# Edge-gated graph network layer with normalised node outputs

A Trainium2 kernel in raw Bass, and a series of changes to it. Each change is traced through the code, then its result is given.

The kernel first builds a DRAM `table` holding, for each node, its projection by `W1` beside its `x` row: TensorE projects groups of nodes into rotating `ps_group` banks, ScalarE copies them out, and DMAs store them. It then walks the edges in batches of `BT` tiles, four batches to a chunk, with a window of `P` destination nodes for each chunk. The Pool queue gathers source rows, for `HELD` chosen batches straight from `x` into `held_x` and for the others from `table` into an `RB`-deep ring in `gath`. TensorE selects the destination side with one-hot matmuls, VectorE and ScalarE form the sigmoid gate, TensorE sums the scaled rows into `ps_sum`, and VectorE normalises each window for the store. Explicit semaphores order the engines and DMAs, and a flag computed on the chip selects a general path when the windows do not fit the edges.

## The inputs

The reference program's inputs, by name, type and shape:

~~~text
x: float32 [12500, 128]
src: int32 [412500]
dst: int32 [412500]
L0_gnn_W1: float32 [128, 128]
L0_gnn_b1: float32 [128]
L0_gnn_W2: float32 [128, 1]
L0_gnn_b2: float32 [1]
L0_gnn_W4: float32 [128, 128]
L0_gnn_b4: float32 [128]
~~~

## The kernel

This version passes the check below. Parts that the changes do not touch are left out, as marked.

~~~python
import concourse.bass as bass
from concourse import mybir
from contextlib import ExitStack
FP32 = mybir.dt.float32
BF16 = mybir.dt.bfloat16
I32 = mybir.dt.int32
ALU = mybir.AluOpType
ACT = mybir.ActivationFunctionType
AX = mybir.AxisListType
P = 128
F = 128
EPS = 1e-5
ROUND = 12582912.0
BT = 7
NB = 4
K = BT * NB
CHUNK = K * P
BATCH = BT * P
NEAR = 42
WK = 3 * NEAR
SW = F + 2
RB = 6
SLOTS = 4
DB = 2
HELD = 22
EARLY = 3
PAIRS = (BT + 1) // 2
STEPS = 4
GT = 4
COLS = 8
BANKS = 7
STAGES = 4
GU = 4
ZR = 10
class Sizes:
    def __init__(self, nodes, edges):
        self.nodes, self.edges = nodes, edges
        self.chunks = edges // CHUNK
        self.batches = self.chunks * NB
        left = edges - self.chunks * CHUNK
        assert 0 < left <= BATCH
        self.left = left
        self.full_tiles = edges // P
        self.last_rows = edges - self.full_tiles * P
        assert 0 < self.last_rows < P
        self.tiles = self.full_tiles + 1
        self.tail_tiles = self.tiles - self.chunks * K
        self.last_base = nodes - P
        self.gp = max(n for n in range(1, P) if edges % (n * GU) == 0 and nodes % (n * GU) == 0)
        self.edge_turns = edges // (self.gp * GU)
        self.node_tiles = nodes // self.gp
        self.tp = max(n for n in range(1, P + 1) if nodes % (n * GT) == 0)
        self.each = nodes // self.tp
        self.groups = self.each // GT
        self.held = [(h + 1) * self.batches // (HELD + 1) for h in range(HELD)]
        assert min(b - a for a, b in zip([0] + self.held, self.held)) > PAIRS * STEPS and self.groups > 16
class Chain:
    def __init__(self, eng, sem, before):
        self.eng, self.sem, self.count = eng, sem, before
    def __call__(self, ins):
        ins.then_inc(self.sem, 1)
        self.count = self.count + 1
        self.eng.wait_ge(self.sem, self.count)
def wait(eng, sem, value):
    if value > 0:
        eng.wait_ge(sem, value)
def build(nc, x, src, dst, W1, b1, W2, b2, W4, b4, x_cols, x_turned, src_tiles, dst_tiles, firsts, out):
    z = Sizes(x.shape[0], src.shape[0])
    with ExitStack() as ctx:
        def sb(name, shape, dt=FP32):
            return ctx.enter_context(nc.sbuf_tensor(name, shape, dt))
        def ps(name, shape, dt=FP32):
            return ctx.enter_context(nc.psum_tensor(name, shape, dt))
        def sem(name):
            return ctx.enter_context(nc.semaphore(name))
        def sems(name, n):
            return [sem(f"{name}{i}") for i in range(n)]
        acc = nc.dram_tensor("acc", (z.nodes + P, F + 1), FP32, kind="Internal").ap()
        table = nc.dram_tensor("table", (z.nodes, 2 * F), FP32, kind="Internal").ap()
        parts_of = nc.dram_tensor("parts_of", (SLOTS, 3 * P, F), BF16, kind="Internal").ap()
# ... lines 81 to 103 left out
        bad = sb("bad", [P, 1])
        arena = sb("arena", [P, RB * BT * 2 * F])
        gath = arena[:, :].rearrange("p (t f) -> p t f", f=2 * F)
        held_x = sb("held_x", [P, HELD * BT, F])
        held_u = sb("held_u", [P, BT, F])
        held_xT = sb("held_xT", [P, 2, P])
# ... lines 110 to 140 left out
        def in_arena(n):
            lo = taken[0]
            taken[0] = lo + n
            assert taken[0] <= RB * BT * 2 * F
            return arena[:, lo:lo + n]
        dst_at = in_arena(z.tiles).bitcast(I32)
        first_i = in_arena(z.batches + 1).bitcast(I32)
# ... lines 148 to 183 left out
        def ps_wgt(g):
            lo = (g % 2) * BT
            return ps_log[:, lo:lo + tiles_of(g)]
        const_in = sem("const_in")
        w_in = sem("w_in")
        iota_done = sem("iota_done")
        const_chain = sem("const_chain")
        const_done = sem("const_done")
        src_in = sems("src_in", EARLY + 1)
        dst_in = sem("dst_in")
        first_in = sem("first_in")
        base_chain = sem("base_chain")
        base_ready = sem("base_ready")
        rel_ready = sem("rel_ready")
        col_placed = sem("col_placed")
        group_in = sems("group_in", COLS)
        turned = sem("turned")
        turn_copied = sem("turn_copied")
        table_out = sems("table_out", STAGES)
        window_in = sems("window_in", 3)
        win_ready = sem("win_ready")
        own_ready = sem("own_ready")
        win_read = sem("win_read")
        high_ready = sem("high_ready")
        rest_ready = sem("rest_ready")
        mid_ready = sem("mid_ready")
        low_ready = sem("low_ready")
        parts_out = sems("parts_out", 2)
        parts_in = sems("parts_in", 2 * NB)
        rows_of_dst_in = sems("rows_of_dst_in", 2)
        held_in = sem("held_in")
        heldT_ready = sem("heldT_ready")
        heldT_copied = sem("heldT_copied")
        held_u_ready = sem("held_u_ready")
        held_u_copied = sem("held_u_copied")
        x_copied = sem("x_copied")
        gathered = sems("gathered", RB)
        away_ready = sem("away_ready")
        hot_ready = sem("hot_ready")
        z_ready = sem("z_ready")
        z_read = sem("z_read")
        relu_ready = sem("relu_ready")
        logit_ready = sem("logit_ready")
        wgt_ready = sem("wgt_ready")
        wgt_col_ready = sem("wgt_col_ready")
        hot_en_ready = sem("hot_en_ready")
        scaled = sem("scaled")
        summed = sem("summed")
        sums_out = sem("sums_out")
        carry_ready = sem("carry_ready")
        rows_chain = sem("rows_chain")
        rows_done = sem("rows_done")
        norm_chain = sem("norm_chain")
        y_ready = sem("y_ready")
        y_out = sems("y_out", 2)
        judge_chain = sem("judge_chain")
        judged = sem("judged")
        total_ready = sem("total_ready")
        flag_chain = sem("flag_chain")
        flag_ready = sem("flag_ready")
        sp_gate = sem("sp_gate")
        act_gate = sem("act_gate")
        pool_gate = sem("pool_gate")
        dve_gate = sem("dve_gate")
        g_clear = sem("g_clear")
        g_cleared = sem("g_cleared")
        g_tile = sem("g_tile")
        g_ids_in = sems("g_ids_in", GU)
        g_x_in = sems("g_x_in", GU)
        g_added = sems("g_added", GU)
        g_node_in = sems("g_node_in", GU)
        g_node_out = sems("g_node_out", GU)
        (g_theta_ready, g_thetaT_ready, g_thetaT_copied, g_hid_ready, g_relu_ready, g_logit_ready,
         g_wgt_ready, g_terms_ready, g_dst_ready, g_spread, g_same_ready, g_to_ready, g_sum_ready,
         g_rows_ready, g_xT_ready, g_xT_copied, g_lin_ready, g_y_ready, g_chain, gn_chain) = [
            sem(name) for name in (
                "g_theta_ready", "g_thetaT_ready", "g_thetaT_copied", "g_hid_ready", "g_relu_ready",
                "g_logit_ready", "g_wgt_ready", "g_terms_ready", "g_dst_ready", "g_spread",
                "g_same_ready", "g_to_ready", "g_sum_ready", "g_rows_ready", "g_xT_ready",
                "g_xT_copied", "g_lin_ready", "g_y_ready", "g_chain", "gn_chain")]
        last_chunk = z.chunks - 1
        all_batches = z.batches + 1
        first_tiles = RB * BT
        def chunk_of(g):
            return min(g // NB, last_chunk)
        def chunk_and_place(g):
            return chunk_of(g), g - chunk_of(g) * NB
        def end_of(c):
            return all_batches if c == last_chunk else (c + 1) * NB
        def tiles_of(g):
            return z.tail_tiles if g == z.batches else BT
        held_no = {g: h for h, g in enumerate(z.held)}
        ringed = [g for g in range(all_batches) if g not in held_no]
        place = {g: n for n, g in enumerate(ringed)}
        def slot_of(g):
            return (place[g] % RB) * BT
        def landed(g):
            return 16 * (BT * (place[g] // RB) + tiles_of(g))
        def held_step(g):
            for h, at in enumerate(z.held):
                n = g - (z.held[h - 1] + 1 if h else 0)
                if g < at:
                    return (h, n // STEPS, n % STEPS) if 0 <= n < PAIRS * STEPS else None
            return None
        def pair(q):
            return range(2 * q, min(BT, 2 * q + 2))
        def wait_for_table(eng):
            for s in range(STAGES):
                eng.wait_ge(table_out[s], 16 * len(range(s, z.groups, STAGES)))
            eng.wait_ge(x_copied, 16 * z.groups)
        def by_chunk(a, k):
            return a[:, 0:z.chunks * k].rearrange("p (c k) -> p c k", k=k)
        def by_batch(a):
            return a[:, 0:z.chunks * K].rearrange("p (c k) -> p c k", k=BT)
        def spread_over(a, n, k):
            return a[:, 0:n].rearrange("p (c a) -> p c a", a=1).to_broadcast([P, n, k])
        def place_bases(dve):
            v = nc.vector
            link = Chain(dve, base_chain, 0)
            dve.wait_ge(first_in, 16)
            n, c = z.batches, z.chunks
            link(v.tensor_scalar(base_i[:, :], by_chunk(first_i, NB)[:, :, 0], z.last_base, None, ALU.min))
            v.tensor_tensor(by_chunk(near_off, NB), by_chunk(first_i, NB), spread_over(base_i, c, NB), ALU.subtract)
            link(v.tensor_tensor(near_off[:, n:n + 1], first_i[:, n:n + 1], base_i[:, c - 1:c], ALU.subtract))
            link(v.tensor_scalar(near_off[:, :], near_off[:, :], 0.0, float(P - NEAR), ALU.max, ALU.min))
            link(v.tensor_scalar(near_row[:, :], near_off[:, :], 3.0, None, ALU.mult))
            v.tensor_copy(base_f[:, :], base_i[:, :]).then_inc(base_ready, 1)
            dve.wait_ge(base_ready, 1)
# ... lines 312 to 315 left out
        def place_rel(dve):
            v = nc.vector
            dve.wait_ge(dst_in, 16)
            lo = z.chunks * K
            v.tensor_tensor(by_chunk(rel, K), by_chunk(dst_at, K), spread_over(base_i, z.chunks, K), ALU.subtract)
            v.tensor_tensor(rel[:, lo:z.tiles], dst_at[:, lo:z.tiles],
                            base_i[:, last_chunk:z.chunks].to_broadcast([P, z.tiles - lo]), ALU.subtract)\
                .then_inc(rel_ready, 1)
            dve.wait_ge(rel_ready, 1)
        def in_table(a, k):
            return a.rearrange("(p i) f -> p i f", i=z.each)[:, k * GT:(k + 1) * GT, :]
        def load_group(sp, k):
            s = k % COLS
            sp.dma_start(group_cols[:, s, :, :], x_turned[:, k * GT:(k + 1) * GT, :]).then_inc(group_in[s], 16)
        def copy_x(sp, k):
            each = z.nodes // z.groups
            sp.dma_start(table[k * each:(k + 1) * each, F:2 * F], x[k * each:(k + 1) * each, :]).then_inc(x_copied, 16)
        def project_group(pe, k):
            s, bank = k % COLS, ps_group[k % BANKS]
            pe.wait_ge(group_in[s], 16 * (k // COLS + 1))
            wait(pe, turn_copied, k - BANKS + 1)
            for t in range(GT):
                last = nc.tensor.matmul(bank[0:z.tp, t, :], group_cols[:, s, t, :], w14[:, 0:F],
                                        start=True, stop=True)
            last.then_inc(turned, 1)
        def copy_group(act, k):
            s = k % STAGES
            act.wait_ge(turned, k + 1)
            wait(act, table_out[s], 16 * (k // STAGES))
            act.sem_inc(act_gate, 1)
            nc.scalar.copy(group_u[0:z.tp, s, :, :], ps_group[k % BANKS][0:z.tp, :, :]).then_inc(turn_copied, 1)
            act.wait_ge(turn_copied, k + 1)
            act.dma_start(in_table(table, k)[:, :, 0:F], group_u[0:z.tp, s, :, :]).then_inc(table_out[s], 16)
        def turn_held(pe, h, q):
            pe.wait_ge(held_in, 16 * BT * HELD)
            wait(pe, held_u_copied, h * PAIRS + q)
            for t, e in enumerate(pair(q)):
                last = nc.tensor.transpose(ps_hid[:, t * P:(t + 1) * P], held_x[:, h * BT + e, :], ident[:, :])
            last.then_inc(heldT_ready, 1)
        def copy_heldT(act, h, q):
            n = len(pair(q))
            act.wait_ge(heldT_ready, h * PAIRS + q + 1)
            wait(act, held_u_ready, h * PAIRS + q)
            nc.scalar.copy(held_xT[:, 0:n, :], ps_hid[:, 0:n * P].rearrange("p (t e) -> p t e", e=P))\
                .then_inc(heldT_copied, 1)
        def project_held(pe, h, q):
            pe.wait_ge(heldT_copied, h * PAIRS + q + 1)
            for t, e in enumerate(pair(q)):
                last = nc.tensor.matmul(ps_hid[:, (2 + t) * P:(3 + t) * P], held_xT[:, t, :], w14[:, 0:F],
                                        start=True, stop=True)
            last.then_inc(held_u_ready, 1)
        def copy_held(act, h, q):
            n = len(pair(q))
            act.wait_ge(held_u_ready, h * PAIRS + q + 1)
            if h:
                act.wait_ge(z_read, z.held[h - 1] + 1)
            nc.scalar.copy(held_u[:, 2 * q:2 * q + n, :],
                           ps_hid[:, 2 * P:(2 + n) * P].rearrange("p (t f) -> p t f", f=F)).then_inc(held_u_copied, 1)
        def load_parts(sp, g):
            buf = g % (2 * NB)
            row = sp.value_load(near_row[0:1, g:g + 1], min_val=0, max_val=3 * (P - NEAR))
            sp.dma_start(parts[0:WK, buf, :], parts_of[chunk_of(g) % SLOTS, bass.ds(row, WK), :])\
                .then_inc(parts_in[buf], 16)
        def store_parts(sp, c):
            sp.wait_ge(low_ready, c + 1)
            sp.sem_inc(sp_gate, 1)
            sp.dma_start(parts_of[c % SLOTS, :, :].rearrange("(p m) f -> p m f", m=3), stage[:, c % 2, :, :])\
                .then_inc(parts_out[c % 2], 16)
            sp.wait_ge(parts_out[c % 2], 16 * (c // 2 + 1))
            sp.sem_inc(sp_gate, 1)
            for g in range(c * NB, end_of(c)):
                load_parts(sp, g)
        def load_window(sp, c):
            base = sp.value_load(base_i[0:1, c:c + 1], min_val=0, max_val=z.last_base)
            sp.dma_start(winT[:, c % 2, :], x_cols[:, bass.ds(base, P)]).then_inc(window_in[c % 3], 16)
            sp.dma_start(window[:, c % 3, :], x[bass.ds(base, P), :]).then_inc(window_in[c % 3], 16)
        def store_result(sp, c):
            sp.wait_ge(y_ready, c + 1)
            if c:
                sp.wait_ge(y_out[(c - 1) % 2], 16 * ((c - 1) // 2 + 1))
            sp.sem_inc(sp_gate, 1)
            base = sp.value_load(base_i[0:1, c:c + 1], min_val=0, max_val=z.last_base)
            sp.dma_start(out[bass.ds(base, P), :], yout[:, c % 2, :]).then_inc(y_out[c % 2], 16)
        def load_src(sp, lo, hi, to):
            sp.dma_start(src_at[:, lo:hi], src_tiles[:, lo:hi]).then_inc(to, 16)
        def windows_sync(sp):
            for h in range(EARLY):
                load_src(sp, z.held[h] * BT, z.held[h] * BT + BT, src_in[h])
            sp.dma_start(first_i[:, :], firsts.rearrange("(a b) -> a b", a=1).to_broadcast([P, all_batches]))\
                .then_inc(first_in, 16)
            for to, what in ((w14[:, 0:F], W1), (w14[:, F:2 * F], W4)):
                sp.dma_start(to, what).then_inc(w_in, 16)
            for k in range(COLS):
                load_group(sp, k)
            for h in range(EARLY + 1):
                lo = z.held[h - 1] * BT + BT if h else 0
                load_src(sp, lo, z.held[h] * BT if h < EARLY else z.tiles, src_in[EARLY])
            for to, what in ((w2[:, :], W2),
                             (b1_rows[:, :], b1.rearrange("(a o) -> a o", a=1).to_broadcast([P, F])),
                             (b4_rows[:, :], b4.rearrange("(a o) -> a o", a=1).to_broadcast([P, F])),
                             (w2_rows[:, :], W2.rearrange("f a -> a f").to_broadcast([P, F])),
                             (b1_col[:, :], b1.rearrange("(p a) -> p a", a=1)),
                             (b2_col[:, :], b2.rearrange("(a o) -> a o", a=1).to_broadcast([P, 1]))):
                sp.dma_start(to, what).then_inc(const_in, 16)
            sp.dma_start(dst_at[:, :], dst_tiles).then_inc(dst_in, 16)
            sp.wait_ge(base_ready, 1)
            sp.sem_inc(sp_gate, 1)
            load_window(sp, 0)
            for k in range(z.groups):
                copy_x(sp, k)
                if k + COLS < z.groups:
                    sp.wait_ge(turned, k + 1)
                    sp.sem_inc(sp_gate, 1)
                    load_group(sp, k + COLS)
            store_parts(sp, 0)
            for c in range(last_chunk + 1):
                if c < last_chunk:
                    wait(sp, rows_done, c - 1)
                    wait(sp, win_ready, c)
                    sp.sem_inc(sp_gate, 1)
                    load_window(sp, c + 1)
                    store_parts(sp, c + 1)
                if c:
                    store_result(sp, c - 1)
            store_result(sp, last_chunk)
            for q in range(2):
                sp.wait_ge(y_out[q], 16 * len(range(q, last_chunk + 1, 2)))
            sp.sem_inc(sp_gate, 1)
        def windows_gpsimd(pool):
            for h, g in enumerate(z.held):
                if h <= EARLY:
                    pool.wait_ge(src_in[h], 16 if h < EARLY else 16 * (EARLY + 1))
                    pool.sem_inc(pool_gate, 1)
                for t in range(BT):
                    ids = bass.IndirectOffsetOnAxis(ap=src_at[:, g * BT + t:g * BT + t + 1], axis=0)
                    nc.gpsimd.indirect_dma_start(held_x[:, h * BT + t, :], None, x, ids).then_inc(held_in, 16)
            wait_for_table(pool)
            pool.wait_ge(judged, 1)
            pool.sem_inc(pool_gate, 1)
            for n, g in enumerate(ringed):
                if n >= RB:
                    pool.wait_ge(scaled, ringed[n - RB] + 1)
                    pool.sem_inc(pool_gate, 1)
                if n >= 3:
                    pool.wait_ge(z_ready, ringed[n - 3] + 1)
                    pool.sem_inc(pool_gate, 1)
                for t in range(tiles_of(g)):
                    ids = bass.IndirectOffsetOnAxis(ap=src_at[:, g * BT + t:g * BT + t + 1], axis=0)
                    nc.gpsimd.indirect_dma_start(gath[:, slot_of(g) + t, :], None, table, ids)\
                        .then_inc(gathered[place[g] % RB], 16)
        def windows_tensor(pe):
            def own_side(g):
                b, buf = g % 2, g % (2 * NB)
                wait(pe, relu_ready, g - 1)
                pe.wait_ge(parts_in[buf], 16 * (g // (2 * NB) + 1))
                pe.wait_ge(hot_ready, g + 1)
                for t in range(tiles_of(g)):
                    last = nc.tensor.matmul(ps_z[b][:, t, :], hot_ne[0:WK, b, t * P:(t + 1) * P],
                                            parts[0:WK, buf, :], start=True, stop=True)
                last.then_inc(z_ready, 1)
            def carry(c):
                pe.wait_ge(carry_ready, c)
                pe.wait_ge(sums_out, c)
                nc.tensor.matmul(ps_sum[:, 0:SW], carry_sel[:, c % 2, :], sums[:, :], start=True, stop=False)
            def add_up(g):
                b = g % 2
                stop = g + 1 == end_of(chunk_of(g))
                pe.wait_ge(hot_en_ready, g + 1)
                pe.wait_ge(scaled, g + 1)
                pe.wait_ge(wgt_col_ready, g + 1)
                for t in range(tiles_of(g)):
                    last = nc.tensor.matmul(ps_sum[:, 0:SW], hot_en[:, b, t, :], scaled_x[:, b, t, :],
                                            start=(g == 0 and t == 0), stop=(stop and t == tiles_of(g) - 1))
                last.then_inc(summed, 1)
            def project_window(c):
                pe.wait_ge(window_in[c % 3], 32 * (c // 3 + 1))
                wait(pe, win_read, c)
                nc.tensor.matmul(ps_win[:, 0:2 * F], winT[:, c % 2, :], w14[:, :], start=True, stop=True)\
                    .then_inc(win_ready, 1)
            pe.wait_ge(w_in, 16 * 2)
            for k in range(z.groups):
                project_group(pe, k)
                if k == z.groups // 2:
                    pe.wait_ge(col_placed, 1)
                    project_window(0)
            pe.wait_ge(turn_copied, z.groups)
            check_tensor(pe)
            own_side(0)
            for g in range(all_batches):
                c, j = chunk_and_place(g)
                if g + 1 < all_batches:
                    own_side(g + 1)
                if j == 0 and c < last_chunk:
                    pe.wait_ge(hot_en_ready, g + 1)
                    project_window(c + 1)
                if j == 0 and c:
                    carry(c)
                add_up(g)
                if held_step(g):
                    h, q, step_no = held_step(g)
                    if step_no == 0:
                        turn_held(pe, h, q)
                    if step_no == 2:
                        project_held(pe, h, q)
        def windows_scalar(act):
            def load_dst_rows(p):
                lo, hi = p * DB * BATCH, min(z.edges, (p + 1) * DB * BATCH)
                nc.scalar.dma_start(dst_rows[0:WK, p % 2, 0:hi - lo],
                                    dst[lo:hi].rearrange("(a e) -> a e", a=1).to_broadcast([WK, hi - lo]))\
                    .then_inc(rows_of_dst_in[p % 2], 16)
            def distance(g):
                b, p, lo = g % 2, g // DB, g % DB * BATCH
                n = tiles_of(g) * P if g < z.batches else z.left
                wait(act, hot_ready, g - 1)
                act.wait_ge(rows_of_dst_in[p % 2], 16 * (p // 2 + 1))
                nc.scalar.activation(away[0:WK, b, 0:n], dst_rows[0:WK, p % 2, lo:lo + n], ACT.Abs,
                                     bias=neg_ids[0:WK, g:g + 1]).then_inc(away_ready, 1)
            def one_hot(g):
                b = g % 2
                n = tiles_of(g) * P if g < z.batches else z.left
                wait(act, z_ready, g - 1)
                act.wait_ge(away_ready, g + 1)
                nc.scalar.activation(hot_ne[0:WK, b, 0:n], away[0:WK, b, 0:n], ACT.Relu, bias=ones_col[0:WK, :],
                                     scale=-1.0).then_inc(hot_ready, 1)
            def gate(g):
                b, n = g % 2, tiles_of(g)
                wait(act, summed, g - 1)
                act.wait_ge(logit_ready, g + 1)
                nc.scalar.activation(ps_wgt(g), logit[:, b, 0:n], ACT.Sigmoid, bias=b2_col[:, :])\
                    .then_inc(wgt_ready, 1)
                nc.scalar.activation(scaled_x[:, b, 0:n, F], logit[:, b, 0:n], ACT.Sigmoid, bias=b2_col[:, :])\
                    .then_inc(wgt_col_ready, 1)
            def high(c):
                act.wait_ge(own_ready, c + 1)
                wait(act, parts_out[c % 2], 16 * (c // 2))
                nc.scalar.copy(stage[:, c % 2, 0, :], own[:, :]).then_inc(high_ready, 1)
            def mid(c):
                act.wait_ge(rest_ready, c + 1)
                nc.scalar.copy(stage[:, c % 2, 1, :], rest[:, :]).then_inc(mid_ready, 1)
# ... lines 555 to 585 left out
                        copy_held(act, h, q)
        def inverse_root(link):
            v = nc.vector
            link(v.tensor_scalar(var[:, :], mv[:, 1:2], EPS, None, ALU.add))
            v.tensor_scalar(neg_half[:, :], var[:, :], -0.5, None, ALU.mult)
            link(v.tensor_scalar(bits[:, :], var[:, :].bitcast(I32), 1, None, ALU.logical_shift_right))
            link(v.tensor_scalar(rstd[:, :].bitcast(I32), bits[:, :], -1.0, float(0x5F3759DF), ALU.mult, ALU.add))
            for _ in range(3):
                link(v.scalar_tensor_tensor(square[:, :], rstd[:, :], rstd[:, :], neg_half[:, :],
                                            ALU.mult, ALU.mult))
                link(v.scalar_tensor_tensor(rstd[:, :], square[:, :], 1.5, rstd[:, :], ALU.add, ALU.mult))
        ROWS, NORM = 4, 9
        def windows_vector(dve):
            v = nc.vector
            def difference(g):
                b, n = g % 2, tiles_of(g)
                dve.wait_ge(z_ready, g + 1)
                if g in held_no:
                    dve.wait_ge(held_u_copied, (held_no[g] + 1) * PAIRS)
                    u = held_u[:, 0:n, :]
                else:
                    dve.wait_ge(gathered[place[g] % RB], landed(g))
                    u = gath[:, slot_of(g):slot_of(g) + n, 0:F]
                v.tensor_tensor(ps_z[b][:, 0:n, :], ps_z[b][:, 0:n, :], u, ALU.subtract).then_inc(z_read, 1)
                dve.wait_ge(z_read, g + 1)
            def weigh(g):
                b, n = g % 2, tiles_of(g)
                wait(dve, logit_ready, g)
                v.scalar_tensor_tensor(diff[:, 0:n, :], ps_z[b][:, 0:n, :], 0.0,
                                       w2_rows[:, :].rearrange("p (a f) -> p a f", a=1).to_broadcast([P, n, F]),
                                       ALU.max, ALU.mult).then_inc(relu_ready, 1)
            def add_logit(g):
                b, n = g % 2, tiles_of(g)
                wait(dve, wgt_col_ready, g - 1)
                dve.wait_ge(relu_ready, g + 1)
                v.tensor_reduce(logit[:, b, 0:n], diff[:, 0:n, :], AX.X, ALU.add).then_inc(logit_ready, 1)
            def one_hot_rows(g):
                b, n, lo = g % 2, tiles_of(g), g * BT
                wait(dve, summed, g - 1)
                v.tensor_tensor(hot_en[:, b, 0:n, :],
                                ps_col.rearrange("p (a n) -> p a n", a=1).to_broadcast([P, n, P]),
                                rel[:, lo:lo + n].rearrange("p (t a) -> p t a", a=1).to_broadcast([P, n, P]),
                                ALU.is_equal).then_inc(hot_en_ready, 1)
            def scale_rows(g):
                b, n = g % 2, tiles_of(g)
                rows = held_x[:, held_no[g] * BT:held_no[g] * BT + n, :] if g in held_no else \
                    gath[:, slot_of(g):slot_of(g) + n, F:2 * F]
                dve.wait_ge(wgt_ready, g + 1)
                v.tensor_tensor(scaled_x[:, b, 0:n, 0:F], rows,
                                ps_wgt(g).rearrange("p (t a) -> p t a", a=1).to_broadcast([P, n, F]), ALU.mult)\
                    .then_inc(scaled, 1)
            def take_sums(c):
                dve.wait_ge(summed, end_of(c))
                v.tensor_copy(sums[:, :], ps_sum[:, 0:SW]).then_inc(sums_out, 1)
            def take_window(c):
                dve.wait_ge(win_ready, c + 1)
                wait(dve, low_ready, c)
                v.tensor_tensor(own[:, :], ps_win[:, 0:F], b1_rows[:, :], ALU.add).then_inc(own_ready, 1)
                wait(dve, rows_done, c - 2)
                v.tensor_tensor(lin[:, c % 3, :], ps_win[:, F:2 * F], b4_rows[:, :], ALU.add).then_inc(win_read, 1)
            def take_high(c):
                dve.wait_ge(high_ready, c + 1)
                v.tensor_tensor(rest[:, :], own[:, :], stage[:, c % 2, 0, :], ALU.subtract).then_inc(rest_ready, 1)
            def low(c):
                dve.wait_ge(mid_ready, c + 1)
                v.tensor_tensor(stage[:, c % 2, 2, :], rest[:, :], stage[:, c % 2, 1, :], ALU.subtract)\
                    .then_inc(low_ready, 1)
            def select_carry(c):
                v.tensor_scalar(carry_sel[:, c % 2, :], col_minus_row[:, :], step[:, c:c + 1], None,
                                ALU.is_equal).then_inc(carry_ready, 1)
            def finish_rows(c):
                link = Chain(dve, rows_chain, c * ROWS)
                dve.wait_ge(sums_out, c + 1)
                dve.wait_ge(win_read, c + 1)
                link(v.tensor_scalar(sw1[:, :], sums[:, F:F + 1], 1.0, None, ALU.add))
                link(v.scalar_tensor_tensor(mix[:, :], window[:, c % 3, :], sw1[:, :],
                                            sums[:, 0:F], ALU.mult, ALU.subtract))
                v.scalar_tensor_tensor(y[:, :], lin[:, c % 3, :], sums[:, F + 1:F + 2],
                                       mix[:, :], ALU.mult, ALU.add).then_inc(rows_done, 1)
                dve.wait_ge(rows_done, c + 1)
                link(v.bn_stats(stats[:, :], y[:, :]))
                dve.sem_inc(dve_gate, 1)
                link(v.bn_aggr(mv[:, :], stats[:, :]))
            def normalise(c):
                link = Chain(dve, norm_chain, c * NORM)
                inverse_root(link)
                dve.sem_inc(dve_gate, 1)
                wait(dve, y_out[c % 2], 16 * (c // 2))
                v.scalar_tensor_tensor(yout[:, c % 2, :], y[:, :], mv[:, 0:1], rstd[:, :].to_broadcast([P, F]),
                                       ALU.subtract, ALU.mult).then_inc(y_ready, 1)
            def judge(piece):
# ... lines 677 to 695 left out
                if piece == 3:
                    for w, (e, most) in enumerate(((0, P - 1.0), (2, P - 1.0), (3, NEAR - 1.0), (5, NEAR - 1.0), (6, 0.0))):
                        v.tensor_scalar(wrong[:, w:w + 1], extremes[:, e:e + 1], most, None, ALU.is_gt)
                    for w, (e, least) in enumerate(((1, 0.0), (2, 0.0), (4, 0.0), (5, 0.0), (7, -float(P)))):
                        v.tensor_scalar(wrong[:, 5 + w:6 + w], extremes[:, e:e + 1], least, None, ALU.is_lt)
                    v.tensor_scalar(wrong[:, 10:11], base_f[:, 0:1], 0.0, None, ALU.not_equal)
                    link(v.tensor_scalar(wrong[:, 11:12], base_f[:, last_chunk:z.chunks], float(z.last_base), None,
# ... lines 703 to 738 left out
        JUDGE = (0, 2, 3, 4)
        def constants_gpsimd(pool):
            nc.gpsimd.iota(col_minus_row[:, :], [[1, P]], base=0, channel_multiplier=-1,
                           allow_small_or_imprecise_dtypes=True).then_inc(iota_done, 1)
            nc.gpsimd.iota(row_no[:, :], [[0, 1]], base=0, channel_multiplier=1,
                           allow_small_or_imprecise_dtypes=True).then_inc(iota_done, 1)
        def constants_vector(dve):
# ... lines 746 to 749 left out
            v.tensor_scalar(before[:, :], col_minus_row[:, :], 0.0, None, ALU.is_lt)
            v.tensor_scalar(ps_col, col_minus_row[:, :], row_no[:, :], None, ALU.add).then_inc(col_placed, 1)
            link(v.tensor_scalar(part_no[:, :], row_no[:, :], 1.0, 1.0 / 3.0, ALU.subtract, ALU.mult))
            link(v.tensor_scalar(node_no[:, :], part_no[:, :], ROUND, None, ALU.add))
# ... lines 754 to 756 left out
            v.memset(hot_ne[:, :, :], 0.0)
            v.tensor_scalar(spare_row[:, :], row_no[:, :], float(z.nodes), None, ALU.add).then_inc(const_done, 1)
            dve.wait_ge(const_done, 1)
        def check_tensor(pe):
            pe.wait_ge(judged, 1)
            nc.tensor.matmul(ps_log[0:1, 0:1], bad[:, :], ones_col[:, :], start=True, stop=True)\
                .then_inc(total_ready, 1)
        def check_vector(dve):
            link = Chain(dve, flag_chain, 0)
            dve.wait_ge(total_ready, 1)
            link(nc.vector.tensor_scalar(flag_f[0:1, :], ps_log[0:1, 0:1], 1.0, None, ALU.min))
            nc.vector.tensor_copy(flag[0:1, :], flag_f[0:1, :]).then_inc(flag_ready, 1)
        G, tiles = z.gp, z.edge_turns * GU
        def edge_tiles(eng, tile):
            with eng.Fori(0, z.edge_turns) as i:
                for u in range(GU):
                    tile(i * GU + u, i, u)
        def node_tiles(eng, tile):
            with eng.Fori(0, z.node_tiles // GU) as i:
                for u in range(GU):
                    tile(i * GU + u, i, u)
        def general_sync(sp):
# ... lines 779 to 788 left out
            def edge(t, i, u):
                sp.wait_ge(g_tile, t + 1)
                sp.dma_start(g_src[0:G, :], src[bass.ds(t * G, G)].rearrange("(p a) -> p a", a=1))\
                    .then_inc(g_ids_in[u], 16)
                sp.dma_start(g_dst[0:G, :], dst[bass.ds(t * G, G)].rearrange("(p a) -> p a", a=1))\
                    .then_inc(g_ids_in[u], 16)
            def node(n, i, u):
                sp.dma_start(g_acc[0:G, :], acc[bass.ds(n * G, G), :]).then_inc(g_node_in[u], 16)
                sp.dma_start(g_x[0:G, :], x[bass.ds(n * G, G), :]).then_inc(g_node_in[u], 16)
                sp.wait_ge(g_y_ready, n + 1)
                sp.dma_start(out[bass.ds(n * G, G), :], yout[0:G, 0, :]).then_inc(g_node_out[u], 16)
                sp.wait_ge(g_node_out[u], 16 * (i + 1))
                sp.sem_inc(sp_gate, 1)
            edge_tiles(sp, edge)
            sp.wait_ge(g_tile, tiles + 1)
            node_tiles(sp, node)
        def general_gpsimd(pool):
            def edge(t, i, u):
                pool.wait_ge(g_ids_in[u], 32 * (i + 1))
                pool.sem_inc(pool_gate, 1)
                for to, ids in ((g_xs, g_src), (g_xd, g_dst)):
                    nc.gpsimd.indirect_dma_start(to[0:G, :], None, x,
                                                 bass.IndirectOffsetOnAxis(ap=ids[0:G, :], axis=0))\
                        .then_inc(g_x_in[u], 16)
                pool.wait_ge(g_rows_ready, t + 1)
                pool.sem_inc(pool_gate, 1)
                nc.gpsimd.indirect_dma_start(acc, bass.IndirectOffsetOnAxis(ap=g_to[0:G, :], axis=0),
                                             g_rows[0:G, :], None, compute_op=ALU.add)\
                    .then_inc(g_added[u], 16)
                pool.wait_ge(g_added[u], 16 * (i + 1))
                pool.sem_inc(g_tile, 1)
            edge_tiles(pool, edge)
# ... lines 821 to 838 left out
            def node(n, i, u):
                pe.wait_ge(g_node_in[u], 32 * (i + 1))
                nc.tensor.transpose(ps_rel[1][:, 0:G], g_x[0:G, :], ident[0:G, 0:G]).then_inc(g_xT_ready, 1)
                pe.wait_ge(g_xT_copied, n + 1)
                nc.tensor.matmul(ps_win[0:G, 0:F], g_xT[:, 0:G], w14[:, F:2 * F], start=True, stop=True)\
                    .then_inc(g_lin_ready, 1)
# ... lines 845 to 847 left out
            def edge(t, i, u):
                act.wait_ge(g_thetaT_ready, t + 1)
                nc.scalar.copy(g_thetaT[:, 0:G], ps_rel[1][:, 0:G]).then_inc(g_thetaT_copied, 1)
                act.wait_ge(g_hid_ready, t + 1)
                nc.scalar.activation(g_hidden[:, 0:G], ps_hid[:, 0:G], ACT.Relu, bias=b1_col[:, :])\
                    .then_inc(g_relu_ready, 1)
                act.wait_ge(g_logit_ready, t + 1)
                nc.scalar.activation(g_wgt[0:G, :], ps_log[0:G, 0:1], ACT.Sigmoid, bias=b2_col[0:G, :])\
                    .then_inc(g_wgt_ready, 1)
            def node(n, i, u):
                act.wait_ge(g_xT_ready, n + 1)
                nc.scalar.copy(g_xT[:, 0:G], ps_rel[1][:, 0:G]).then_inc(g_xT_copied, 1)
            edge_tiles(act, edge)
            node_tiles(act, node)
        def general_vector(dve):
            EDGE, NODE = 4, 14
# ... lines 864 to 906 left out
            node_tiles(dve, node)
        def unless_placed(eng, general):
            eng.wait_ge(flag_ready, 1)
            asked = eng.value_load(flag[0:1, :], min_val=0, max_val=1)
            with eng.If(asked > 0):
                general(eng)
        block = ctx.enter_context(nc.Block())
        @block.sync
        def _(sp):
            windows_sync(sp)
            unless_placed(sp, general_sync)
        @block.gpsimd
        def _(pool):
            constants_gpsimd(pool)
            windows_gpsimd(pool)
            unless_placed(pool, general_gpsimd)
        @block.tensor
        def _(pe):
            pe.wait_ge(const_done, 1)
            windows_tensor(pe)
            unless_placed(pe, general_tensor)
        @block.scalar
        def _(act):
            act.wait_ge(const_done, 1)
            windows_scalar(act)
            unless_placed(act, general_scalar)
        @block.vector
        def _(dve):
            constants_vector(dve)
            windows_vector(dve)
            unless_placed(dve, general_vector)
_INS = ["x", "src", "dst", "L0_gnn_W1", "L0_gnn_b1", "L0_gnn_W2", "L0_gnn_b2", "L0_gnn_W4", "L0_gnn_b4"]
# ... lines 939 to 951 left out
def kernel(**inputs):
    import concourse.bacc as _bacc
    from concourse import mybir as _mybir
    from concourse.bass_utils import run_bass_kernel_spmd as _run
    nc = _bacc.Bacc("TRN2", target_bir_lowering=False, num_devices=1)
    arrays = lay_out(inputs)
    args = [nc.dram_tensor(name, a.shape, _mybir.dt.from_np(a.dtype), kind="ExternalInput").ap()
            for name, a in arrays.items()]
    out = nc.dram_tensor("out", arrays["in_x"].shape, _mybir.dt.float32, kind="ExternalOutput").ap()
    build(nc, *args, out)
    r = _run(nc, [arrays], core_ids=[0])
    return r.results[0]["out"]
~~~

## The check

Each version is built for the chip and then run in the instruction-level simulator with its race detector on. The run must end, and the outputs must be finite and agree with the reference within bounds. A version can fail by a data race (a PSUM bank conflict among them), a semaphore race, a deadlock, NaN or inf, wrong values, a read of memory that it has not written, or a refusal by the build. The simulator fills memory that was never written with NaN and refuses most reads of bytes that still belong to an earlier tile.

## Change 1, to the kernel above

~~~diff
--- before.py
+++ after.py
@@ -19,11 +19,13 @@
 NEAR = 42
 WK = 3 * NEAR
 SW = F + 2
+AHEAD = 3
 RB = 6
 SLOTS = 4
 DB = 2
 HELD = 22
 EARLY = 3
+PACE = {10: 12, 13: 18, 16: 24}
 PAIRS = (BT + 1) // 2
 STEPS = 4
 GT = 4
@@ -279,6 +281,9 @@
             return (place[g] % RB) * BT
         def landed(g):
             return 16 * (BT * (place[g] // RB) + tiles_of(g))
+        ring_gathers = [(g, t) for g in ringed for t in range(tiles_of(g))]
+        def landed_so_far(g, t):
+            return 16 * (BT * (place[g] // RB) + t + 1)
         def held_step(g):
             for h, at in enumerate(z.held):
                 n = g - (z.held[h - 1] + 1 if h else 0)
@@ -446,7 +451,13 @@
                 if h <= EARLY:
                     pool.wait_ge(src_in[h], 16 if h < EARLY else 16 * (EARLY + 1))
                     pool.sem_inc(pool_gate, 1)
+                if h in PACE:
+                    pool.wait_ge(turned, PACE[h])
+                    pool.sem_inc(pool_gate, 1)
                 for t in range(BT):
+                    if h * BT + t >= AHEAD:
+                        pool.wait_ge(held_in, 16 * (h * BT + t - AHEAD + 1))
+                        pool.sem_inc(pool_gate, 1)
                     ids = bass.IndirectOffsetOnAxis(ap=src_at[:, g * BT + t:g * BT + t + 1], axis=0)
                     nc.gpsimd.indirect_dma_start(held_x[:, h * BT + t, :], None, x, ids).then_inc(held_in, 16)
             wait_for_table(pool)
@@ -456,10 +467,11 @@
                 if n >= RB:
                     pool.wait_ge(scaled, ringed[n - RB] + 1)
                     pool.sem_inc(pool_gate, 1)
-                if n >= 3:
-                    pool.wait_ge(z_ready, ringed[n - 3] + 1)
-                    pool.sem_inc(pool_gate, 1)
                 for t in range(tiles_of(g)):
+                    if n * BT + t >= AHEAD:
+                        g_in, t_in = ring_gathers[n * BT + t - AHEAD]
+                        pool.wait_ge(gathered[place[g_in] % RB], landed_so_far(g_in, t_in))
+                        pool.sem_inc(pool_gate, 1)
                     ids = bass.IndirectOffsetOnAxis(ap=src_at[:, g * BT + t:g * BT + t + 1], axis=0)
                     nc.gpsimd.indirect_dma_start(gath[:, slot_of(g) + t, :], None, table, ids)\
                         .then_inc(gathered[place[g] % RB], 16)
~~~

The change makes the Pool queue wait, before each indirect gather, until the gather three places earlier counts as landed in `held_in` or `gathered`, adds `PACE` waits on `turned`, and drops the ring's wait on `z_ready`. Two things are to be checked: whether each threshold on `held_in` and `gathered` can be reached only by the gathers it names, and whether `scaled` alone protects `gath` slots from early reuse.

`held_in` is one semaphore, and each held gather ends in `.then_inc(held_in, 16)`. For `h` = 0 the Pool queue issues `t` = 0, 1 and 2 with no wait between them, so gathers worth 48 can be in flight when `t` = 3 waits for `16 * (h * BT + t - AHEAD + 1)` = 16. The Trainium skill's page "DMA: Bandwidth & Descriptors" says that 16 engines each post their own +1, and that a later DMA on a shared semaphore can fill an earlier one's count. Gather 0, gather 2 or a mixture can therefore supply the 16, which is a semaphore race. The `gathered` waits repeat the fault, but the held loop runs first.

The values would not be harmed: these waits only pace issue, `turn_held` waits for the full `16 * BT * HELD`, and `difference` waits for the full `landed(g)`.

At ring place `n`, the slot last belonged to `ringed[n - RB]`. `scale_rows` reads it and increments `scaled`, after a gate computed from what `difference` read. That place holds, but the first does not.

Verdict: it fails with a semaphore race.

Result: the version failed with a semaphore race.

~~~text
SemaphoreRace: Pool (I-12299) waits for semaphore $151 held_in >= 16, which can be met by Pool (I-12291) (incremented it to 16) and also by Pool (I-12297) (incremented it to 48): on hardware the wait may pass after either.
~~~

## Change 2, to the kernel above

This one passes the check and is taken as given; a later change starts from it.

~~~diff
--- before.py
+++ after.py
@@ -24,6 +24,7 @@
 DB = 2
 HELD = 22
 EARLY = 3
+PACE = {10: 12, 13: 18, 16: 24}
 PAIRS = (BT + 1) // 2
 STEPS = 4
 GT = 4
@@ -445,6 +446,9 @@
             for h, g in enumerate(z.held):
                 if h <= EARLY:
                     pool.wait_ge(src_in[h], 16 if h < EARLY else 16 * (EARLY + 1))
+                    pool.sem_inc(pool_gate, 1)
+                if h in PACE:
+                    pool.wait_ge(turned, PACE[h])
                     pool.sem_inc(pool_gate, 1)
                 for t in range(BT):
                     ids = bass.IndirectOffsetOnAxis(ap=src_at[:, g * BT + t:g * BT + t + 1], axis=0)
~~~

## Change 3, to the kernel above

~~~diff
--- before.py
+++ after.py
@@ -20,15 +20,17 @@
 WK = 3 * NEAR
 SW = F + 2
 RB = 6
+SB = 3
 SLOTS = 4
 DB = 2
-HELD = 22
+HELD = 21
 EARLY = 3
+PACE = {10: 12, 13: 18, 16: 24}
 PAIRS = (BT + 1) // 2
 STEPS = 4
 GT = 4
 COLS = 8
-BANKS = 7
+BANKS = 6
 STAGES = 4
 GU = 4
 ZR = 10
~~~

The change lowers `HELD` from 22 to 21 and `BANKS` from 7 to 6, and defines `SB` and `PACE`. Two things are to be checked: whether the wait on `turn_copied` in `project_group` covers the last copy out of the `ps_group` bank about to be rewritten, and whether the positions in `z.held`, the size of `held_x` and the `held_in` total agree for 21 held batches.

`project_group` writes `ps_group[k % BANKS]`; `copy_group` reads that bank and adds 1 to `turn_copied`. With `BANKS` = 6, group k reuses the bank of group k - 6, whose copy brings `turn_copied` to k - 5. `wait(pe, turn_copied, k - BANKS + 1)` asks for exactly k - 5: no wait for k = 0 to 5, each bank's first use, then 1 at k = 6. The Trainium skill's page "PSUM — Partial Sum Buffer" gives ScalarE a strict FIFO queue, so the count names the copies in order and the bank is free.

`z.held` now uses `(h + 1) * self.batches // 22`, whose smallest gap is `batches // 22`. The kernel meets its assertion with divisor 23, so `batches // 23` is at least 17, and the new gap is no smaller. `held_x` holds 21 * 7 = 147 tiles, and `h * BT + t` runs from 0 to 146. Those 147 gathers add 2352 to `held_in`, which is the `16 * BT * HELD` of `turn_held`. For `h` = 3, `src_in[EARLY]` receives four loads, the 64 awaited. All counts agree.

Verdict: it passes the check.

Result: the version passed the check.

## Change 4, on top of change 2

~~~diff
--- before.py
+++ after.py
@@ -19,6 +19,7 @@
 NEAR = 42
 WK = 3 * NEAR
 SW = F + 2
+AHEAD = 3
 RB = 6
 SLOTS = 4
 DB = 2
@@ -212,13 +213,13 @@
         parts_out = sems("parts_out", 2)
         parts_in = sems("parts_in", 2 * NB)
         rows_of_dst_in = sems("rows_of_dst_in", 2)
-        held_in = sem("held_in")
+        held_in = sems("held_in", AHEAD)
         heldT_ready = sem("heldT_ready")
         heldT_copied = sem("heldT_copied")
         held_u_ready = sem("held_u_ready")
         held_u_copied = sem("held_u_copied")
         x_copied = sem("x_copied")
-        gathered = sems("gathered", RB)
+        gathered = sems("gathered", AHEAD)
         away_ready = sem("away_ready")
         hot_ready = sem("hot_ready")
         z_ready = sem("z_ready")
@@ -278,8 +279,12 @@
         place = {g: n for n, g in enumerate(ringed)}
         def slot_of(g):
             return (place[g] % RB) * BT
-        def landed(g):
-            return 16 * (BT * (place[g] // RB) + tiles_of(g))
+        def first_of(g):
+            return place[g] * BT
+        def wait_landed(eng, g):
+            end = first_of(g) + tiles_of(g)
+            for m in range(end - AHEAD, end):
+                eng.wait_ge(gathered[m % AHEAD], 16 * (m // AHEAD + 1))
         def held_step(g):
             for h, at in enumerate(z.held):
                 n = g - (z.held[h - 1] + 1 if h else 0)
@@ -348,7 +353,8 @@
             act.wait_ge(turn_copied, k + 1)
             act.dma_start(in_table(table, k)[:, :, 0:F], group_u[0:z.tp, s, :, :]).then_inc(table_out[s], 16)
         def turn_held(pe, h, q):
-            pe.wait_ge(held_in, 16 * BT * HELD)
+            for m in range(HELD * BT - AHEAD, HELD * BT):
+                pe.wait_ge(held_in[m % AHEAD], 16 * (m // AHEAD + 1))
             wait(pe, held_u_copied, h * PAIRS + q)
             for t, e in enumerate(pair(q)):
                 last = nc.tensor.transpose(ps_hid[:, t * P:(t + 1) * P], held_x[:, h * BT + e, :], ident[:, :])
@@ -451,8 +457,12 @@
                     pool.wait_ge(turned, PACE[h])
                     pool.sem_inc(pool_gate, 1)
                 for t in range(BT):
+                    m = h * BT + t
+                    if m >= AHEAD:
+                        pool.wait_ge(held_in[m % AHEAD], 16 * (m // AHEAD))
+                        pool.sem_inc(pool_gate, 1)
                     ids = bass.IndirectOffsetOnAxis(ap=src_at[:, g * BT + t:g * BT + t + 1], axis=0)
-                    nc.gpsimd.indirect_dma_start(held_x[:, h * BT + t, :], None, x, ids).then_inc(held_in, 16)
+                    nc.gpsimd.indirect_dma_start(held_x[:, m, :], None, x, ids).then_inc(held_in[m % AHEAD], 16)
             wait_for_table(pool)
             pool.wait_ge(judged, 1)
             pool.sem_inc(pool_gate, 1)
@@ -460,13 +470,14 @@
                 if n >= RB:
                     pool.wait_ge(scaled, ringed[n - RB] + 1)
                     pool.sem_inc(pool_gate, 1)
-                if n >= 3:
-                    pool.wait_ge(z_ready, ringed[n - 3] + 1)
-                    pool.sem_inc(pool_gate, 1)
                 for t in range(tiles_of(g)):
+                    m = first_of(g) + t
+                    if m >= AHEAD:
+                        pool.wait_ge(gathered[m % AHEAD], 16 * (m // AHEAD))
+                        pool.sem_inc(pool_gate, 1)
                     ids = bass.IndirectOffsetOnAxis(ap=src_at[:, g * BT + t:g * BT + t + 1], axis=0)
                     nc.gpsimd.indirect_dma_start(gath[:, slot_of(g) + t, :], None, table, ids)\
-                        .then_inc(gathered[place[g] % RB], 16)
+                        .then_inc(gathered[m % AHEAD], 16)
         def windows_tensor(pe):
             def own_side(g):
                 b, buf = g % 2, g % (2 * NB)
@@ -608,7 +619,7 @@
                     dve.wait_ge(held_u_copied, (held_no[g] + 1) * PAIRS)
                     u = held_u[:, 0:n, :]
                 else:
-                    dve.wait_ge(gathered[place[g] % RB], landed(g))
+                    wait_landed(dve, g)
                     u = gath[:, slot_of(g):slot_of(g) + n, 0:F]
                 v.tensor_tensor(ps_z[b][:, 0:n, :], ps_z[b][:, 0:n, :], u, ALU.subtract).then_inc(z_read, 1)
                 dve.wait_ge(z_read, g + 1)
~~~

The change splits `held_in` and `gathered` into `AHEAD` semaphores taken in rotation, makes each gather wait for the one three earlier, and drops the ring's `z_ready` wait. Two things are to be checked: whether the last three counts awaited in `wait_landed` and `turn_held` imply that all earlier gathers have landed, and whether `scaled` keeps a `gath` slot from being overwritten before its readers finish.

Gather `m` adds 16 to `held_in[m % AHEAD]`, and for `m` of 3 or more it is issued only after that semaphore reaches `16 * (m // AHEAD)`, the total of all its predecessors there. Each semaphore thus has at most one gather in flight, and only gather `m` can raise it to `16 * (m // AHEAD + 1)`. `turn_held` awaits `m` = 151, 152 and 153 at 816, 816 and 832; the 154 gathers split into 51, 51 and 52 on those semaphores, so these are full totals. In the ring only the last batch can be short, so `first_of(g) + t` is consecutive. The last three numbers in `wait_landed` cover all three remainders, and each implies its predecessors.

Place `n` reuses the slot of `ringed[n - RB]`, after `scaled` reaches that batch plus 1. `scale_rows` reads columns `F:2 * F` and increments `scaled`. It waits for `wgt_ready`, which follows `logit_ready`, `relu_ready` and the `ps_z` that `difference` wrote from columns `0:F`. Both reads are finished. `z_ready` marks matmuls on `hot_ne` and `parts`, which read no `gath`, so dropping it leaves no reader of a slot unguarded; the ring's first use of `arena`, where `dst_at` and `first_i` also lie, still follows the wait on `judged`.

Verdict: it passes the check.

Result: the version passed the check.
